# A change to a kernel

A Trainium2 kernel in raw Bass. Each change is traced through the code before it is run; then its result is given, and at the end why.

## The inputs

From the reference program:

~~~python
kernel_name = 'mk_flamingo_gated_d4_seqx_r8_5ed4c8'
~~~

The reference program's inputs, by name, type and shape:

~~~text
x: float32 [16, 128, 256]
ctx_2048: float32 [16, 128, 256]
g_xattn: float32 [4]
g_ffn: float32 [4]
L0_xattn_time_decay: float32 [256]
L0_xattn_time_first: float32 [256]
L0_ffn_input2: float32 [256, 256]
L0_ffn_scale: float32 []
L0_ffn_scale1: float32 []
L1_xattn_Wh: float32 [2, 128, 128]
L1_xattn_wg_w: float32 [256, 256]
L1_xattn_wo_w: float32 [256, 256]
L1_xattn_gn_gamma: float32 [256]
L1_xattn_gn_beta: float32 [256]
L1_ffn_gate_w: float32 [256, 32]
L1_ffn_wg: float32 [32, 256, 96]
L1_ffn_wu: float32 [32, 256, 96]
L1_ffn_wd: float32 [32, 96, 256]
L1_ffn_sg: float32 [256, 192]
L1_ffn_su: float32 [256, 192]
L1_ffn_sd: float32 [192, 256]
L2_ffn_gate_w: float32 [704, 256]
L2_ffn_up_w: float32 [704, 256]
L2_ffn_down_w: float32 [256, 704]
L2_ffn_gate_s: float32 [704]
L2_ffn_up_s: float32 [704]
L2_ffn_down_s: float32 [256]
L3_ffn_gate_w: float32 [1024, 256]
L3_ffn_gate_b: float32 [1024]
L3_ffn_val_w: float32 [1024, 256]
L3_ffn_val_b: float32 [1024]
L3_ffn_out_w: float32 [256, 1024]
L3_ffn_out_b: float32 [256]
~~~

## The kernel

This version passes the check below. Parts that the changes do not touch are left out, as marked.

~~~python
from contextlib import ExitStack
import concourse.bass as bass
from concourse import mybir
B, T, C = 16, 128, 256
P = 128
CH = C // P
GB = 4
NG = B // GB
W = GB * T
EPS = 1e-5
GN_EPS = 1e-3
F32 = mybir.dt.float32
# ... lines 13 to 17 left out
AX = mybir.AxisListType
class Steps:
    def __init__(self, eng, sem, base=0, guard=None):
        self.eng, self.sem, self.base, self.guard, self.n = eng, sem, base, guard, 0
    def on(self, ins):
        self.n += 1
        ins.then_inc(self.sem, 1)
    def __call__(self, ins):
        self.on(ins)
# ... lines 27 to 32 stand in the diff
        self.sems = []
        ctx.callback(self.clear)
# ... lines 35 to 42 left out
    def sem(self, name):
        s = self.ctx.enter_context(self.nc.semaphore(f"{self.name}_{name}"))
        self.sems.append(s.num)
        return s
    def sb(self, name, shape, dt=F32):
        return self.ctx.enter_context(self.nc.sbuf_tensor(f"{self.name}_{name}", shape, dt))
    def ps(self, name, shape, dt=F32):
        return self.ctx.enter_context(self.nc.psum_tensor(f"{self.name}_ps_{name}", shape, dt))
class Norm:
    GUESS = float(0x5F3759DF)
    def __init__(self, ph, stats, eps, scale=1.0):
        self.stats, self.eps, self.scale = stats, eps, scale
        self.mean = ph.sb("mean", [P, B])
        self.rstd = ph.sb("rstd", [P, B])
        self.t = ph.sb("norm_tmp", [P, 4, B])
        self.chain = ph.sem("norm_chain")
    def on_vector(self, nc, dve):
        step = Steps(dve, self.chain)
        s, y = self.stats, self.rstd[:]
        total, diff, var, a = (self.t[:, i] for i in range(4))
# ... lines 63 to 72 left out
        for _ in range(3):
            step(nc.vector.scalar_tensor_tensor(a, y, -0.5, y, ALU.mult, ALU.mult))
            step(nc.vector.tensor_tensor(a, a, var, ALU.mult))
            step(nc.vector.scalar_tensor_tensor(y, a, 1.5, y, ALU.add, ALU.mult))
        if self.scale != 1.0:
            step(nc.vector.tensor_scalar(y, y, self.scale, None, ALU.mult))
# ... lines 79 to 84 stand in the diff
    stats = ph.sem("stats")
    gates_in = ph.sb("gates_in", [P, 8])
    tanh_done = ph.sem("tanh_done")
    bf_done = ph.sem("ident_bf_done")
    with nc.Block() as block:
        @block.sync
        def _(sp):
            sp.dma_start(g.x[:], a["x"].rearrange("b t c -> t b c")).then_inc(loaded, 16)
            sp.dma_start(gates_in[:], a["gates"]).then_inc(loaded, 16)
            sp.dma_start(g.ident[:], a["ident"]).then_inc(loaded, 16)
            sp.wait_ge(loaded, 48)
        @block.scalar
        def _(act):
            act.wait_ge(loaded, 48)
            nc.scalar.activation(g.gates[:], gates_in[:], ACT.Tanh).then_inc(tanh_done, 1)
        @block.vector
# ... lines 101 to 109 stand in the diff
    decay_in = ph.sb("decay_in", [P, 2, CH])
    ch = ph.sb("ch", [P, 6, CH])
    decay = ph.sb("decay", [P, CH, W])
    xn = ph.sb("xn", [P, 2, GB, C])
# ... lines 114 to 119 left out
    sb = ph.sb("sb", [P, 2, CH, W])
# ... lines 121 to 128 left out
    setup = ph.sem("setup")
# ... lines 130 to 135 left out
    x_done = ph.sem("x_done")
    chain = ph.sem("chain")
# ... lines 138 to 143 left out
        def _(sp):
            sp.dma_start(decay_in[:], a["decay"]).then_inc(decay_loaded, 16)
            for k in range(2):
                sp.dma_start(v[:, k], v_dram[k]).then_inc(v_loaded[k], 16)
            with sp.Fori(1, NG // 2) as j:
                for k in range(2):
                    sp.wait_ge(x_done, (2 * j + k - 1) * GB)
                    sp.dma_start(v[:, k], v_dram[2 * j + k]).then_inc(v_loaded[k], 16)
# ... lines 152 to 166 left out
        def _(pool):
            with pool.Fori(0, NG // 2) as j:
                for k in range(2):
                    pool.wait_ge(e_ready, 2 * j + k + 1)
                    pool.wait_ge(v_loaded[k], 16 * j + 16)
                    nc.gpsimd.tensor_tensor(e1v[:, k], e1[:, k], v[:, k], ALU.mult)
                    nc.gpsimd.tensor_tensor(e2v[:, k], e2[:, k], v[:, k], ALU.mult).then_inc(ev_ready, 1)
# ... lines 174 to 232 left out
    ph = Phase(nc, ctx, "fp8")
    norm = Norm(ph, g.stats, EPS)
# ... lines 235 to 240 left out
    xn = ph.sb("xn", [P, 2, GB, C])
    power = ph.sb("power", [P, GB, C])
    q = ph.sb("q", [P, 2, GB, C], BF16)
    qt = ph.sb("qt", [P, 2, CH, W], BF16)
    psq = [ph.ps(f"q{i}", [P, CH, W], BF16) for i in range(2)]
    psy = [ph.ps(f"y{i}", [P, GB, C]) for i in range(2)]
    w_loaded = ph.sem("w_loaded")
    setup = ph.sem("setup")
    chain = ph.sem("chain")
    w_ready = ph.sem("w_ready")
    q_ready = ph.sem("q_ready")
    qt_made = ph.sem("qt_made")
    qt_ready = ph.sem("qt_ready")
    y_ready = ph.sem("y_ready")
    x_done = ph.sem("x_done")
# ... lines 256 to 263 left out
        def _(sp):
            sp.dma_start(w_in[:], a["fp8_w"]).then_inc(w_loaded, 16)
            sp.dma_start(scales[:], a["fp8_scales"]).then_inc(w_loaded, 16)
# ... lines 267 to 293 left out
        def _(act):
            with act.Fori(0, NG // 2) as j:
                for k in range(2):
                    act.wait_ge(qt_made, 2 * j + k + 1)
                    nc.scalar.copy(qt[:, k], psq[k][:]).then_inc(qt_ready, 1)
# ... lines 299 to 316 left out
RH = 2
def retention_scores_phase(nc, ctx, a, g):
    ph = Phase(nc, ctx, "scores")
    norm = Norm(ph, g.stats, EPS)
# ... lines 321 to 324 left out
    xn = ph.sb("xn", [P, GB, C])
    xt = ph.sb("xt", [P, CH, W])
    ct = ph.sb("ct", [P, 2, CH, W])
    qt = ph.sb("qt", [P, RH, W])
# ... lines 329 to 336 left out
    xt_made = ph.sem("xt_made")
# ... lines 338 to 340 left out
    q_ready = ph.sem("q_ready")
# ... lines 342 to 346 left out
    s_made = ph.sem("s_made")
    chain = ph.sem("chain")
# ... lines 349 to 351 left out
        def _(sp):
            sp.dma_start(wh[:], a["ret_wh"]).then_inc(w_loaded, 16)
            sp.dma_start(wg[:], a["ret_wg"]).then_inc(w_loaded, 16)
            sp.dma_start(mask[:], a["ret_mask"]).then_inc(w_loaded, 16)
            for k in range(2):
                sp.dma_start(ct[:, k], c_dram[k]).then_inc(c_loaded[k], 16)
            with sp.Fori(1, NG // 2) as j:
                for k in range(2):
                    sp.wait_ge(v_made, 2 * j + k - 1)
                    sp.dma_start(ct[:, k], c_dram[2 * j + k]).then_inc(c_loaded[k], 16)
# ... lines 362 to 380 left out
        def _(act):
            with act.Fori(0, NG) as n:
                act.wait_ge(xt_made, n + 1)
                nc.scalar.copy(xt[:], ps_a[:]).then_inc(xt_ready, 1)
                act.wait_ge(q_made, n + 1)
                nc.scalar.copy(qt[:], ps_b[:]).then_inc(q_ready, 1)
                act.wait_ge(w_made, n + 1)
                nc.scalar.activation(g.w[:, bass.ds(n * GB, GB)].rearrange("p b c -> p (b c)"),
                                     ps_c[:].rearrange("p a b -> p (a b)"), ACT.Relu).then_inc(w_ready, 1)
            act.wait_ge(w_ready, NG)
# ... lines 391 to 438 left out
    ph = Phase(nc, ctx, "ret")
# ... lines 440 to 444 left out
    norm = Norm(ph, ostats, GN_EPS)
    yt = ph.sb("yt", [P, 2, CH, W])
    yn = ph.sb("yn", [P, 2, GB, C])
    pso = [ph.ps(f"o{i}", [P, RH, GB, P]) for i in range(2)]
    psz = [ph.ps(f"z{i}", [P, GB, C]) for i in range(2)]
    w_loaded = ph.sem("w_loaded")
    o_made = ph.sem("o_made")
# ... lines 452 to 457 left out
    x_done = ph.sem("x_done")
    chain = ph.sem("chain")
# ... lines 460 to 464 left out
        def _(sp):
            sp.dma_start(wo[:], a["ret_wo"]).then_inc(w_loaded, 16)
            sp.dma_start(gamma[:], a["ret_gamma"]).then_inc(w_loaded, 16)
            sp.dma_start(beta[:], a["ret_beta"]).then_inc(w_loaded, 16)
        @block.scalar
        def _(act):
            with act.Fori(0, NG // 2) as j:
                for k in range(2):
                    act.wait_ge(o_made, 2 * j + k + 1)
                    dst = o[:, bass.ds((2 * j + k) * GB, GB)].rearrange("p b (h c) -> p h b c", h=RH)
                    nc.scalar.copy(dst, pso[k][:]).then_inc(o_ready, 1)
            with act.Fori(0, NG // 2) as j:
                for k in range(2):
                    act.wait_ge(yt_made, 2 * j + k + 1)
                    nc.scalar.copy(yt[:, k], pso[k][:].rearrange("p h b c -> p h (b c)")).then_inc(yt_ready, 1)
# ... lines 480 to 535 left out
    ph = Phase(nc, ctx, "keep")
# ... lines 537 to 544 left out
NE, TOP, FE, FS = 32, 6, 96, 192
CR = 2 * (NE + 1)
PADS = 8
def split_norm(nc, ctx, a, g, name, router):
    ph = Phase(nc, ctx, name)
    norm = Norm(ph, g.stats, EPS)
    xn = ph.sb("xn", [P, 2, GB, C])
# ... lines 552 to 554 left out
    xt_made = ph.sem("xt_made")
# ... lines 556 to 560 left out
        scores = ph.sb("scores", [P, 2, GB, NE + PADS])
        kept = ph.sb("kept", [P, 2, GB, NE + PADS])
        top = ph.sb("top", [P, GB, 8])
        total = ph.sb("total", [P, GB, 1])
# ... lines 565 to 571 left out
        passed = ph.sem("passed")
# ... lines 573 to 577 left out
        chain = ph.sem("chain")
# ... lines 579 to 582 left out
            def _(sp):
                sp.dma_start(gate_w[:], a["moe_gate_w"]).then_inc(w_loaded, 16)
# ... lines 585 to 643 left out
        def _(pool):
            with pool.Fori(0, NG // 2) as j:
                for k in range(2):
                    n = 2 * j + k
                    pool.wait_ge(high_ready, n + 1)
                    for h in range(CH):
                        nc.gpsimd.tensor_tensor(g.xl[:, h, bass.ds(n * W, W)], xt[:, k, h],
                                                g.xh[:, h, bass.ds(n * W, W)], ALU.subtract).then_inc(low_ready, 1)
            pool.wait_ge(low_ready, CH * NG)
# ... lines 653 to 678 left out
def gated_ffn(nc, ctx, a, g, name, groups, weights, gate, combine=None, scales=None):
    ph = Phase(nc, ctx, name)
# ... lines 681 to 686 left out
    hid = ph.sb("hid", [P, 2, W])
# ... lines 688 to 698 left out
    silu_ready = ph.sem("silu_ready")
    prod_ready = ph.sem("prod_ready")
    hid_ready = ph.sem("hid_ready")
# ... lines 702 to 704 left out
    x_done = ph.sem("x_done")
    stats_done = ph.sem("stats_done")
    chain = ph.sem("chain")
# ... lines 708 to 716 left out
        down = ph.sb("down", [P, C])
# ... lines 718 to 721 left out
    with nc.Block() as block:
# ... lines 723 to 767 left out
        def _(pool):
            split_low(pool, 0)
            for grp, n in enumerate(groups):
                if grp + 1 < len(groups):
                    split_low(pool, grp + 1)
                with pool.Fori(0, CHUNKS) as c:
                    for t in range(n):
                        idx = counts[grp] + n * c + t
                        pool.wait_ge(hid_h_ready, idx + 1)
                        nc.gpsimd.tensor_tensor(hid_l[:, t % 3], hid[:, t % 2], hid_h[:, t % 3],
                                                ALU.subtract).then_inc(hid_l_ready, 1)
        @block.vector
        def _(dve):
# ... lines 781 to 788 left out
            for grp, n in enumerate(groups):
# ... lines 790 to 793 left out
                with dve.Fori(0, CHUNKS) as c:
                    for t in range(n):
# ... lines 796 to 804 left out
                        else:
                            u = starts[grp] + t
                            nc.vector.scalar_tensor_tensor(hid[:, t % 2], psu[t % 2][:], unit[:, 1, u:u + 1],
                                                           silu[:, t % 2], ALU.mult, ALU.mult).then_inc(hid_ready, 1)
# ... lines 809 to 812 left out
                    if scales:
                        wide = down[:].rearrange("p (o c) -> p o c", o=1).to_broadcast([P, GB, C])
                        nc.vector.tensor_tensor(scaled[:], ys, wide, ALU.mult).then_inc(chain, 1)
                        dve.wait_ge(chain, CHUNKS * grp + c + 1)
                        nc.vector.tensor_tensor(xs, scaled[:], xs, ALU.add).then_inc(x_done, 1)
                    else:
# ... lines 819 to 827 stand in the diff
            for grp, n in enumerate(groups):
                wh, wl = high[grp % 2], low[grp % 2]
# ... lines 830 to 832 left out
                def up(c, t):
                    idx = counts[grp] + n * c + t
                    if t >= 2:
                        pe.wait_ge(hid_ready, idx - 1)
                    elif not (grp == 0):
                        pe.wait_ge(hid_ready, counts[grp] + n * c)
# ... lines 839 to 874 left out
    ph = Phase(nc, ctx, "exp")
# ... lines 876 to 883 left out
    ph = Phase(nc, ctx, "swi")
# ... lines 885 to 890 left out
HT = 8
BLK = 32
NBLK = P // BLK
NGRP = T // BLK
MAXROW = 3 * HT
SB = C // BLK
# ... lines 897 to 917 stand in the diff
    rstd_s = ph.sb("rstd_s", [P, B])
    sel_raw = ph.sb("sel_raw", [P, 2, NGRP, P])
# ... lines 920 to 922 left out
    kin = ph.sb("kin", [P, 2, NGRP, C])
# ... lines 924 to 926 left out
    vin = ph.sb("vin", [P, 2, HT, SB * NGRP])
# ... lines 928 to 930 left out
    qh = ph.sb("qh", [P, C], F32R)
# ... lines 932 to 935 left out
    prob = ph.sb("prob", [P, 4, 4 * C])
# ... lines 937 to 939 left out
    rec = ph.sb("rec", [P, 2 * NGRP, NBLK])
    vals = ph.sb("vals", [P, 2 * NGRP, NBLK, HT])
    at = ph.sb("at", [P, 2 * NGRP, NBLK, HT])
    psq = ph.ps("q", [P, 2, 2 * C])
    psm = ph.ps("m", [P, 4 * C])
    pss = ph.ps("s", [P, 4 * C])
    pso = ph.ps("o", [P, NGRP, C])
    const_loaded = ph.sem("const_loaded")
# ... lines 948 to 953 stand in the diff
    chain = ph.sem("chain")
    khi_ready = ph.sem("khi_ready")
# ... lines 956 to 959 left out
    q_ready = ph.sem("q_ready")
# ... lines 961 to 963 left out
    max_done = ph.sem("max_done")
    rows_made = ph.sem("rows_made")
    qm_ready = ph.sem("qm_ready")
    s_made = ph.sem("s_made")
    prob_ready = ph.sem("prob_ready")
    high_ready = ph.sem("high_ready")
    low_ready = {True: ph.sem("low_by_vector"), False: ph.sem("low_by_pool")}
    av_done = ph.sem("av_done")
# ... lines 972 to 974 left out
    xt_made = ph.sem("xt_made")
    x_done = ph.sem("x_done")
    NDVE = 6
# ... lines 978 to 993 left out
    with nc.Block() as block:
# ... lines 995 to 998 left out
            def load(b, k):
                sp.dma_start(kin[:, k], a["ca_k"][b]).then_inc(k_loaded[k], 16)
                sp.dma_start(vin[:, k], a["ca_v"][b]).then_inc(k_loaded[k], 16)
# ... lines 1002 to 1060 left out
        def _(dve):
# ... lines 1062 to 1071 left out
            def body(b, k):
# ... lines 1073 to 1114 left out
                for n in range(NS):
# ... lines 1116 to 1131 left out
                    if n == 3 and within(b + 1):
                        add_max(b + 1, other, 0)
                    if n == 6 and within(b + 1):
                        add_max(b + 1, other, 1)
                if step.n < NDVE:
# ... lines 1137 to 1145 stand in the diff
                def evacuate(pair):
                    act.wait_ge(av_done, NS * (b - 1) + 4 * pair + 4)
                    if not isinstance(b, int) or b >= 2:
                        act.wait_ge(ot_made, b - 1)
                    nc.scalar.copy(osb[:, 2 * pair:2 * pair + 2], pso[0:VC, 2 * pair:2 * pair + 2]).then_inc(
                        o_ready, 1)
                for n in range(NS):
                    if within(b):
                        act.wait_ge(s_made, NS * b + n + 1)
# ... lines 1155 to 1168 left out
        def _(pe):
            pe.wait_ge(const_ready, 1)
            def body(b, k):
# ... lines 1172 to 1244 left out
                for n in range(NS):
# ... lines 1246 to 1266 left out
                    if n == 7 and within(b - 1):
                        transpose_sums()
            pipeline(pe, -2, B + 1, B, 2, 2, body)
# ... lines 1270 to 1275 stand in the diff
    rstd_s = ph.sb("rstd_s", [P, B])
    hmask = ph.sb("hmask", [P, HH])
    tri_in = ph.sb("tri_in", [P, 4, T])
    tri = ph.sb("tri", [P, 4, T], BF16)
    kin = ph.sb("kin", [P, 2, CH, T])
    vin = ph.sb("vin", [P, 2, C])
# ... lines 1282 to 1307 stand in the diff
    s_made = ph.sem("s_made")
    max_done = ph.sem("max_done")
    s_ready = ph.sem("s_ready")
    prob_ready = ph.sem("prob_ready")
# ... lines 1312 to 1359 stand in the diff
            step = Steps(dve, setup)
            step(nc.vector.tensor_scalar(rstd_s[:], norm.rstd[:], float(HC) ** -0.5, None, ALU.mult))
            dve.wait_ge(const_loaded, 32)
            step(nc.vector.tensor_copy(tri[:], tri_in[:]))
# ... lines 1364 to 1444 stand in the diff
def bit_phase(nc, ctx, a, g):
    ph = Phase(nc, ctx, "bit")
    norm = Norm(ph, g.stats, EPS)
# ... lines 1448 to 1455 left out
    gw_row = ph.sb("gw_row", [P, 3])
    bias = [ph.sb(f"bias{i}", [P, HID]) for i in range(2)]
    out_bias = ph.sb("out_bias", [P, C])
    xn = ph.sb("xn", [P, 2, C])
    rnd = ph.sb("rnd", [P, 2, C])
    qx = ph.sb("qx", [P, 2, C], BF16)
    qxt = ph.sb("qxt", [P, 2, CH, T], BF16)
    sx = ph.sb("sx", [P, 2, 8])
    pre = ph.sb("pre", [P, 2, HID])
# ... lines 1465 to 1470 stand in the diff
    ps_t = ph.ps("t", [P, HB, T], BF16)
    ps_q = ph.ps("q", [P, CH, T], BF16)
    ps_g = ph.ps("g", [P, HID])
    ps_v = ph.ps("v", [P, HID])
    ps_y = ph.ps("y", [P, C])
    w_loaded = [ph.sem(f"w_loaded{i}") for i in range(2)]
    b_loaded = ph.sem("b_loaded")
    setup = ph.sem("setup")
# ... lines 1479 to 1482 left out
    chain = ph.sem("chain")
    q_ready = ph.sem("q_ready")
    qt_made = ph.sem("qt_made")
    qt_ready = ph.sem("qt_ready")
    gv_made = ph.sem("gv_made")
    pre_ready = ph.sem("pre_ready")
    silu_ready = ph.sem("silu_ready")
    h_ready = ph.sem("h_ready")
    ht_made = ph.sem("ht_made")
    ht_ready = ph.sem("ht_ready")
# ... lines 1493 to 1499 stand in the diff
            for n in range(3):
                if n == 2:
                    sp.wait_ge(w_free, 1)
                sp.dma_start(w_in[n % 2][:], a[names[n]]).then_inc(w_loaded[n % 2], 16)
            for n, name in enumerate(("bit_gate_b", "bit_val_b")):
                sp.dma_start(bias[n][:], a[name]).then_inc(b_loaded, 16)
            sp.dma_start(out_bias[:], a["bit_out_b"]).then_inc(b_loaded, 16)
            with sp.Fori(0, B) as b:
                sp.wait_ge(x_ready, b + 1)
# ... lines 1509 to 1515 left out
        def _(dve):
# ... lines 1517 to 1519 left out
            for n in range(3):
# ... lines 1521 to 1528 left out
                nc.vector.tensor_scalar(wq[n][:], w[:], MAGIC_ROUND, None, ALU.subtract).then_inc(w_free, 1)
                dve.wait_ge(w_free, n + 1)
            nc.vector.engine_nop().then_inc(w_ready, 1)
            dve.wait_ge(b_loaded, 48)
            def quantise(step, src, tmp, dst, n, k):
                m, inv, scale = (sx[:, k, 4 * n + i:4 * n + i + 1] for i in range(3))
                step(nc.vector.tensor_reduce(m, src, AX.X, ALU.max, apply_absolute_value=True))
                step(nc.vector.tensor_scalar(m, m, 1e-5, None, ALU.max))
                step(nc.vector.reciprocal(inv, m))
# ... lines 1538 to 1583 stand in the diff
                pe.wait_ge(sums_ready, n + 1)
                nc.tensor.matmul(ps_y[:, n:n + 1], ones[:], sums[:, n:n + 1], start=True, stop=True).then_inc(
                    sums_made, 1)
# ... lines 1587 to 1629 stand in the diff
    with nc.Block() as block:
        @block.sync
        def _(sp):
            sp.dma_start(g.out.rearrange("b t c -> t b c"), g.x[:]).then_inc(stored, 16)
            sp.wait_ge(stored, 16)
# ... lines 1635 to 1646 left out
        g.stats = whole.sb("stats", [P, B, 6])
        g.gates = whole.sb("gates", [P, 8])
        g.ident = whole.sb("ident", [P, P])
        g.ident_bf = whole.sb("ident_bf", [P, P], BF16)
# ... lines 1651 to 1729 left out
    tri = np.where(np.arange(T)[None, :] > np.arange(T)[:, None], -1e30, 0.0).astype(np.float32)
# ... lines 1731 to 1750 left out
~~~

## The check

Each version is built for the chip and then run in the instruction-level simulator with its race detector on. The run must end, and the outputs must be finite and agree with the reference within bounds. A version can fail by a data race, a semaphore race, a deadlock, NaN or inf, wrong values, a read of memory that it has not written, or a refusal by the build. The simulator fills memory that was never written with NaN and refuses most reads of bytes that still belong to an earlier tile. The race detector takes semaphore waits and drains, with what follows from them, as order. Queue order serves between TensorE's matmuls and transposes, except in the row-tile case below; on another engine it does not order a compute instruction's write after an earlier compute instruction's read, whatever the distance. It also counts as data races, when nothing orders them, two engines on one PSUM bank and 32-partition quadrant, reads included; two matmuls from different row tiles of one tiling mode into one bank and quadrant; and two Pool instructions in which different Q7 cores both read or both write the same 16 partitions, the cores being counted from each operand's start partition. A wait on an engine's compute instruction covers its earlier compute instructions. Most reads of SBUF or PSUM bytes last written under another tensor's name are refused, padding included.

## Change 1, to the kernel above

~~~diff
--- before.py
+++ after.py
@@ -27,6 +27,21 @@
         self.eng.wait_ge(self.sem, self.base + self.n)
         if self.guard:
             self.eng.sem_inc(self.guard, 1)
+def wait(eng, sem, value):
+    if not isinstance(value, int) or value > 0:
+        eng.wait_ge(sem, value)
+def pipeline(eng, first, last, count, behind, ahead, body):
+    lo = behind
+    rounds = (count - ahead - lo) // 2
+    for b in range(first, lo):
+        body(b, b % 2)
+    with eng.Fori(0, rounds) as j:
+        for i in range(2):
+            body(2 * j + (lo + i), (lo + i) % 2)
+    for b in range(lo + 2 * rounds, last + 1):
+        body(b, b % 2)
+def within(b):
+    return not isinstance(b, int) or 0 <= b < B
 class Phase:
     def __init__(self, nc, ctx, name):
         self.nc, self.ctx, self.name = nc, ctx, name
@@ -79,6 +94,11 @@
     def apply(self, nc, out, x, b):
         return nc.vector.tensor_scalar(out, x[:, b], self.mean[:, bass.ds(b, 1)], self.rstd[:, bass.ds(b, 1)],
                                        ALU.subtract, ALU.mult)
+def row_stats(nc, dve, g, done):
+    with dve.Fori(0, B // 4) as j:
+        for i in range(4):
+            nc.vector.bn_stats(g.stats[:, 4 * j + i], g.x[:, 4 * j + i]).then_inc(done, 1)
+    dve.wait_ge(done, B)
 def load_phase(nc, ctx, a, g):
     ph = Phase(nc, ctx, "load")
     loaded = ph.sem("loaded")
@@ -101,9 +121,7 @@
         def _(dve):
             dve.wait_ge(loaded, 48)
             nc.vector.tensor_copy(g.ident_bf[:], g.ident[:]).then_inc(bf_done, 1)
-            with dve.Fori(0, B) as b:
-                nc.vector.bn_stats(g.stats[:, b], g.x[:, b]).then_inc(stats, 1)
-            dve.wait_ge(stats, B)
+            row_stats(nc, dve, g, stats)
 def wkv_phase(nc, ctx, a, g):
     ph = Phase(nc, ctx, "wkv")
     norm = Norm(ph, g.stats, EPS)
@@ -819,9 +837,7 @@
                         nc.vector.scalar_tensor_tensor(xs, ys, g.gates[:, gate:gate + 1], xs, ALU.mult,
                                                        ALU.add).then_inc(x_done, 1)
             dve.wait_ge(x_done, 1 + CHUNKS * len(groups))
-            with dve.Fori(0, B) as b:
-                nc.vector.bn_stats(g.stats[:, b], g.x[:, b]).then_inc(stats_done, 1)
-            dve.wait_ge(stats_done, B)
+            row_stats(nc, dve, g, stats_done)
         @block.tensor
         def _(pe):
             pe.sem_inc(down_done, 1)
@@ -897,21 +913,6 @@
 VC = (NBLK + 1) * 2 * HT
 NS = 2 * NGRP
 ON_VECTOR = (3, 7)
-def wait(eng, sem, value):
-    if not isinstance(value, int) or value > 0:
-        eng.wait_ge(sem, value)
-def pipeline(eng, first, last, count, behind, ahead, body):
-    lo = behind
-    rounds = (count - ahead - lo) // 2
-    for b in range(first, lo):
-        body(b, b % 2)
-    with eng.Fori(0, rounds) as j:
-        for i in range(2):
-            body(2 * j + (lo + i), (lo + i) % 2)
-    for b in range(lo + 2 * rounds, last + 1):
-        body(b, b % 2)
-def within(b):
-    return not isinstance(b, int) or 0 <= b < B
 def channel_attention_phase(nc, ctx, a, g):
     ph = Phase(nc, ctx, "ca")
     norm = Norm(ph, g.stats, EPS)
@@ -948,6 +949,7 @@
     k_loaded = [ph.sem(f"k_loaded{i}") for i in range(2)]
     setup = ph.sem("setup")
     const_ready = ph.sem("const_ready")
+    stats_done = ph.sem("stats_done")
     passed = ph.sem("passed")
     zeros_ready = ph.sem("zeros_ready")
     pool_chain = ph.sem("pool_chain")
@@ -1137,9 +1139,7 @@
                     dve.sem_inc(chain, NDVE - step.n)
             pipeline(dve, -2, B + 1, B, 2, 2, body)
             dve.wait_ge(x_done, B)
-            with dve.Fori(0, B) as b:
-                nc.vector.bn_stats(g.stats[:, b], g.x[:, b]).then_inc(setup, 1)
-            dve.wait_ge(setup, step.n + B)
+            row_stats(nc, dve, g, stats_done)
         @block.scalar
         def _(act):
             def body(b, k):
@@ -1270,6 +1270,8 @@
 HEADS = 16
 HC = C // HEADS
 HH = P // HC
+QH = HH // 2
+NQ = HEADS // QH
 def causal_attention_phase(nc, ctx, a, g):
     ph = Phase(nc, ctx, "causal")
     norm = Norm(ph, g.stats, EPS)
@@ -1282,26 +1284,27 @@
     kz = [ph.sb(f"kz{i}", [P, CH, HH, T]) for i in range(2)]
     vz = [ph.sb(f"vz{i}", [P, HEADS, P]) for i in range(2)]
     q = ph.sb("q", [P, C])
-    qt = ph.sb("qt", [P, CH, T])
+    qt = [ph.sb(f"qt{i}", [P, CH, T]) for i in range(2)]
     s = ph.sb("s", [P, 2, HH, T])
     mx = ph.sb("mx", [P, 2, HH, 1])
-    prob = ph.sb("prob", [P, 2, HH, T])
-    total = ph.sb("total", [P, HEADS, 1])
+    prob = [ph.sb(f"prob{i}", [P, HEADS, T]) for i in range(2)]
+    total = ph.sb("total", [P, 2, HEADS, 1])
     rec = ph.sb("rec", [P, HEADS, 1])
-    pt = ph.sb("pt", [P, 2, HH, T])
+    pt = ph.sb("pt", [P, HEADS, T])
     ot = ph.sb("ot", [P, CH, T])
     out = ph.sb("out", [P, HEADS, HC])
-    psq = ph.ps("q", [P, 2, C])
+    psq = ph.ps("q", [P, C])
     pss = [ph.ps(f"s{i}", [P, HH, T]) for i in range(2)]
-    psp = ph.ps("p", [P, HH, T])
+    psp = [ph.ps(f"p{i}", [P, QH, T]) for i in range(2)]
     pso = ph.ps("o", [P, CH, T])
     const_loaded = ph.sem("const_loaded")
     kv_loaded = [ph.sem(f"kv_loaded{i}") for i in range(2)]
     setup = ph.sem("setup")
+    stats_done = ph.sem("stats_done")
     const_ready = ph.sem("const_ready")
     passed = ph.sem("passed")
-    pool_chain = ph.sem("pool_chain")
-    kv_ready = ph.sem("kv_ready")
+    kz_steps = ph.sem("kz_steps")
+    vz_steps = ph.sem("vz_steps")
     q_ready = ph.sem("q_ready")
     qt_made = ph.sem("qt_made")
     qt_ready = ph.sem("qt_ready")
@@ -1312,48 +1315,49 @@
     total_done = ph.sem("total_done")
     pt_made = ph.sem("pt_made")
     pt_ready = ph.sem("pt_ready")
-    o_made = ph.sem("o_made")
+    av_done = ph.sem("av_done")
     ot_ready = ph.sem("ot_ready")
     xt_made = ph.sem("xt_made")
+    x_done = ph.sem("x_done")
     chain = ph.sem("chain")
-    NPOOL = HH + 2
-    NDVE = 4
-    AHEAD = 3
+    NDVE = 2
     with nc.Block() as block:
         @block.sync
         def _(sp):
             sp.dma_start(hmask[:], a["causal_hmask"]).then_inc(const_loaded, 16)
             sp.dma_start(tri_in[:], a["causal_tri"]).then_inc(const_loaded, 16)
             k_dram = a["ctx_t"].rearrange("h p (b t) -> b p h t", t=T)
-            def load(b, k):
+            def body(b, k):
+                wait(sp, kz_steps, HH * (b - 1))
+                sp.sem_inc(passed, 1)
+                wait(sp, vz_steps, CH * (b - 1))
+                sp.sem_inc(passed, 1)
                 sp.dma_start(kin[:, k], k_dram[b]).then_inc(kv_loaded[k], 16)
                 sp.dma_start(vin[:, k], a["ctx"][b]).then_inc(kv_loaded[k], 16)
-            for k in range(2):
-                load(k, k)
-            with sp.Fori(1, B // 2) as j:
-                for k in range(2):
-                    sp.wait_ge(kv_ready, 2 * j + k - 1)
-                    load(2 * j + k, k)
+            pipeline(sp, 0, B - 1, B, 2, 0, body)
         @block.gpsimd
         def _(pool):
             pool.wait_ge(const_loaded, 32)
             pool.wait_ge(const_ready, 1)
-            with pool.Fori(0, B // 2) as j:
-                step = Steps(pool, pool_chain, 2 * NPOOL * j, guard=passed)
-                for k in range(2):
-                    pool.wait_ge(kv_loaded[k], 32 * j + 32)
-                    pool.wait_ge(o_made, AHEAD + 2 * j + k - 1)
+            def body(b, k):
+                other = (k + 1) % 2
+                if within(b + 1):
+                    wait(pool, av_done, NQ * b)
+                    pool.sem_inc(passed, 1)
+                    for h in range(CH):
+                        cols = vz[other][:, h * HH:(h + 1) * HH].rearrange("p i c -> p (i c)")
+                        diag = bass.AP(cols.tensor, cols.offset, [list(cols.ap[0]), [P + HC, HH], [1, HC]])
+                        nc.gpsimd.tensor_scalar(
+                            diag, vin[:, other, h * P:(h + 1) * P].rearrange("p (i c) -> p i c", c=HC), 1.0, 0.0,
+                            ALU.mult, ALU.add).then_inc(vz_steps, 1)
+                if within(b + 2):
+                    pool.wait_ge(kv_loaded[k], 16 * (b + 2 - k) + 32)
+                    wait(pool, s_made, CH * (b + 1))
                     pool.sem_inc(passed, 1)
                     for i in range(HH):
-                        step(nc.gpsimd.tensor_scalar(kz[k][:, :, i], kin[:, k], hmask[:, i:i + 1], 1.0, ALU.mult,
-                                                     ALU.mult))
-                    for h in range(CH):
-                        cols = vz[k][:, h * HH:(h + 1) * HH].rearrange("p i c -> p (i c)")
-                        diag = bass.AP(cols.tensor, cols.offset, [list(cols.ap[0]), [P + HC, HH], [1, HC]])
-                        step(nc.gpsimd.tensor_scalar(
-                            diag, vin[:, k, h * P:(h + 1) * P].rearrange("p (i c) -> p i c", c=HC), 1.0, 0.0,
-                            ALU.mult, ALU.add))
-                    pool.sem_inc(kv_ready, 1)
+                        nc.gpsimd.tensor_scalar(kz[k][:, :, i], kin[:, k], hmask[:, i:i + 1], 1.0, ALU.mult,
+                                                ALU.mult).then_inc(kz_steps, 1)
+            pipeline(pool, -2, B, B, 1, 2, body)
         @block.vector
         def _(dve):
             norm.on_vector(nc, dve)
@@ -1364,81 +1368,132 @@
             for i in range(2):
                 step(nc.vector.memset(vz[i][:], 0.0))
             nc.vector.engine_nop().then_inc(const_ready, 1)
-            with dve.Fori(0, B // 2) as j:
-                step = Steps(dve, chain, 2 * NDVE * j)
-                for k in range(2):
-                    b = 2 * j + k
-                    nc.vector.tensor_scalar(q[:], g.x[:, b], norm.mean[:, bass.ds(b, 1)], rstd_s[:, bass.ds(b, 1)],
-                                            ALU.subtract, ALU.mult).then_inc(q_ready, 1)
-                    for h in range(CH):
-                        dve.wait_ge(s_made, CH * b + h + 1)
-                        nc.vector.tensor_reduce(mx[:, h], pss[h][:], AX.X, ALU.max).then_inc(max_done, 1)
-                        dve.wait_ge(max_done, CH * b + h + 1)
-                        nc.vector.tensor_tensor(s[:, h], pss[h][:], mx[:, h].to_broadcast([P, HH, T]),
-                                                ALU.subtract).then_inc(s_ready, 1)
-                    for h in range(CH):
-                        dve.wait_ge(prob_ready, CH * b + h + 1)
-                        nc.vector.tensor_reduce(total[:, h * HH:(h + 1) * HH], prob[:, h], AX.X,
-                                                ALU.add).then_inc(total_done, 1)
-                    dve.wait_ge(total_done, CH * b + CH)
-                    step(nc.vector.reciprocal(rec[:], total[:]))
-                    dve.wait_ge(xt_made, b + 1)
-                    step(nc.vector.tensor_tensor(out[:], psq[:, 1].rearrange("p (i c) -> p i c", c=HC),
+            def body(b, k):
+                step = Steps(dve, chain, NDVE * (b + 2))
+                other = (k + 1) % 2
+                def shift(h):
+                    n = CH * (b + 1) + h
+                    dve.wait_ge(s_made, n + 1)
+                    nc.vector.tensor_reduce(mx[:, h], pss[h][:], AX.X, ALU.max).then_inc(max_done, 1)
+                    dve.wait_ge(max_done, n + 1)
+                    wait(dve, prob_ready, n + 1 - CH)
+                    nc.vector.tensor_tensor(s[:, h], pss[h][:], mx[:, h].to_broadcast([P, HH, T]),
+                                            ALU.subtract).then_inc(s_ready, 1)
+                def add_up(batch, i, h):
+                    dve.wait_ge(prob_ready, CH * batch + h + 1)
+                    nc.vector.tensor_reduce(total[:, i, h * HH:(h + 1) * HH], prob[i][:, h * HH:(h + 1) * HH], AX.X,
+                                            ALU.add).then_inc(total_done, 1)
+                if within(b):
+                    add_up(b, k, 1)
+                if within(b + 2):
+                    wait(dve, qt_made, b + 2)
+                    nc.vector.tensor_scalar(q[:], g.x[:, b + 2], norm.mean[:, bass.ds(b + 2, 1)],
+                                            rstd_s[:, bass.ds(b + 2, 1)], ALU.subtract, ALU.mult).then_inc(q_ready, 1)
+                if within(b + 1):
+                    shift(0)
+                if within(b - 1):
+                    n = b - 1
+                    dve.wait_ge(total_done, CH * b)
+                    step(nc.vector.reciprocal(rec[:], total[:, other]))
+                    dve.wait_ge(xt_made, b)
+                    step(nc.vector.tensor_tensor(out[:], psq[:].rearrange("p (i c) -> p i c", c=HC),
                                                  rec[:].to_broadcast([P, HEADS, HC]), ALU.mult))
-                    step(nc.vector.scalar_tensor_tensor(g.x[:, b], out[:].rearrange("p i c -> p (i c)"),
-                                                        g.gates[:, 3:4], g.x[:, b], ALU.mult, ALU.add))
-                    step(nc.vector.bn_stats(g.stats[:, b], g.x[:, b]))
+                    nc.vector.scalar_tensor_tensor(g.x[:, n], out[:].rearrange("p i c -> p (i c)"), g.gates[:, 3:4],
+                                                   g.x[:, n], ALU.mult, ALU.add).then_inc(x_done, 1)
+                if within(b + 1):
+                    shift(1)
+                    add_up(b + 1, other, 0)
+                if step.n < NDVE:
+                    dve.sem_inc(chain, NDVE - step.n)
+            pipeline(dve, -2, B, B, 1, 2, body)
+            dve.wait_ge(x_done, B)
+            row_stats(nc, dve, g, stats_done)
         @block.scalar
         def _(act):
-            with act.Fori(0, B // 2) as j:
-                for k in range(2):
-                    b = 2 * j + k
-                    act.wait_ge(qt_made, b + 1)
-                    nc.scalar.copy(qt[:], psq[:, 0].rearrange("p (h t) -> p h t", t=T)).then_inc(qt_ready, 1)
-                    for h in range(CH):
-                        act.wait_ge(s_ready, CH * b + h + 1)
-                        nc.scalar.activation(prob[:, h], s[:, h], ACT.Exp).then_inc(prob_ready, 1)
-                    for h in range(CH):
-                        act.wait_ge(pt_made, CH * b + h + 1)
-                        nc.scalar.copy(pt[:, h], psp[:]).then_inc(pt_ready, 1)
-                    act.wait_ge(o_made, AHEAD + b + 1)
+            def body(b, k):
+                other = (k + 1) % 2
+                def exponential(h):
+                    n = CH * (b + 1) + h
+                    act.wait_ge(s_ready, n + 1)
+                    wait(act, pt_made, NQ * (b - 1) + 2 * h + 2)
+                    wait(act, total_done, CH * (b - 1) + h + 1)
+                    nc.scalar.activation(prob[other][:, h * HH:(h + 1) * HH], s[:, h], ACT.Exp).then_inc(prob_ready, 1)
+                def transposed(u):
+                    act.wait_ge(pt_made, NQ * b + u + 1)
+                    wait(act, av_done, NQ * (b - 1) + u + 1)
+                    nc.scalar.copy(pt[:, u * QH:(u + 1) * QH], psp[u % 2][:]).then_inc(pt_ready, 1)
+                if within(b - 1):
+                    act.wait_ge(av_done, NQ * b)
+                    wait(act, xt_made, b - 1)
                     nc.scalar.copy(ot[:], pso[:]).then_inc(ot_ready, 1)
+                for h in range(CH):
+                    if within(b):
+                        transposed(2 * h)
+                        transposed(2 * h + 1)
+                    if h == 1 and within(b + 2):
+                        act.wait_ge(qt_made, b + 3)
+                        nc.scalar.copy(qt[k][:], psq[:].rearrange("p (h t) -> p h t", t=T)).then_inc(qt_ready, 1)
+                    if within(b + 1):
+                        exponential(h)
+            pipeline(act, -2, B, B, 1, 2, body)
         @block.tensor
         def _(pe):
             pe.wait_ge(const_ready, 1)
-            pe.sem_inc(o_made, AHEAD)
-            with pe.Fori(0, B // 2) as j:
-                for k in range(2):
-                    b = 2 * j + k
-                    pe.wait_ge(q_ready, b + 1)
+            def body(b, k):
+                other = (k + 1) % 2
+                def scores(h):
+                    if h == 0:
+                        pe.wait_ge(qt_ready, b + 2)
+                        pe.wait_ge(kz_steps, HH * (b + 2))
+                    wait(pe, s_ready, CH * b + h + 1)
+                    for m in range(2):
+                        dst = pss[h][:, 4 * m:4 * m + 4]
+                        nc.tensor.matmul(dst, g.ident_bf[:], tri[:], start=True, stop=False)
+                        ins = nc.tensor.matmul(dst, qt[other][:, h], kz[other][:, h, 4 * m:4 * m + 4], start=False,
+                                               stop=True)
+                    ins.then_inc(s_made, 1)
+                def transposes(u):
+                    pe.wait_ge(prob_ready, CH * b + u // 2 + 1)
+                    wait(pe, pt_ready, NQ * b + u - 1)
+                    pe.sem_inc(passed, 1)
+                    for i in range(QH):
+                        ins = nc.tensor.transpose(psp[u % 2][:, i], prob[k][:, u * QH + i], g.ident[:])
+                    ins.then_inc(pt_made, 1)
+                def values(batch, i, u):
+                    pe.wait_ge(pt_ready, NQ * batch + u + 1)
+                    if u == 0:
+                        pe.wait_ge(vz_steps, CH * (batch + 1))
+                        wait(pe, ot_ready, batch)
+                    for m in range(QH):
+                        head = u * QH + m
+                        ins = nc.tensor.matmul(pso[:, u // 2], vz[i][:, head], pt[:, head], start=(head % HH == 0),
+                                               stop=(head % HH == HH - 1))
+                    ins.then_inc(av_done, 1)
+                for u in range(NQ):
+                    if within(b):
+                        transposes(u)
+                    if u % 2 == 0 and within(b + 1):
+                        scores(u // 2)
+                    if u and within(b):
+                        values(b, k, u - 1)
+                    if u == 1 and within(b - 1):
+                        pe.wait_ge(ot_ready, b)
+                        wait(pe, qt_ready, b + 2 if within(b + 1) else B)
+                        pe.sem_inc(passed, 1)
+                        for h in range(CH):
+                            ins = nc.tensor.transpose(psq[:, h * P:(h + 1) * P], ot[:, h], g.ident[:])
+                        ins.then_inc(xt_made, 1)
+                if within(b):
+                    values(b, k, NQ - 1)
+                if within(b + 2):
+                    pe.wait_ge(q_ready, b + 3)
+                    wait(pe, qt_ready, b + 2)
+                    wait(pe, x_done, b)
+                    pe.sem_inc(passed, 1)
                     for h in range(CH):
-                        ins = nc.tensor.transpose(psq[:, 0, h * T:(h + 1) * T], q[:, h * P:(h + 1) * P], g.ident[:])
+                        ins = nc.tensor.transpose(psq[:, h * T:(h + 1) * T], q[:, h * P:(h + 1) * P], g.ident[:])
                     ins.then_inc(qt_made, 1)
-                    pe.wait_ge(qt_ready, b + 1)
-                    pe.wait_ge(kv_ready, b + 1)
-                    for h in range(CH):
-                        for m in range(2):
-                            dst = pss[h][:, 4 * m:4 * m + 4]
-                            nc.tensor.matmul(dst, g.ident_bf[:], tri[:], start=True, stop=False)
-                            ins = nc.tensor.matmul(dst, qt[:, h], kz[k][:, h, 4 * m:4 * m + 4], start=False, stop=True)
-                        ins.then_inc(s_made, 1)
-                    for h in range(CH):
-                        pe.wait_ge(prob_ready, CH * b + h + 1)
-                        if h:
-                            pe.wait_ge(pt_ready, CH * b + h)
-                        for i in range(HH):
-                            ins = nc.tensor.transpose(psp[:, i], prob[:, h, i], g.ident[:])
-                        ins.then_inc(pt_made, 1)
-                    for h in range(CH):
-                        pe.wait_ge(pt_ready, CH * b + h + 1)
-                        for i in range(HH):
-                            ins = nc.tensor.matmul(pso[:, h], vz[k][:, h * HH + i], pt[:, h, i], start=(i == 0),
-                                                   stop=(i == HH - 1))
-                    ins.then_inc(o_made, 1)
-                    pe.wait_ge(ot_ready, b + 1)
-                    for h in range(CH):
-                        ins = nc.tensor.transpose(psq[:, 1, h * P:(h + 1) * P], ot[:, h], g.ident[:])
-                    ins.then_inc(xt_made, 1)
+            pipeline(pe, -2, B, B, 1, 2, body)
 HID = 4 * C
 HB = HID // P
 MAGIC_ROUND = 1.5 * 2.0 ** 23
@@ -1465,6 +1520,7 @@
     act_g = ph.sb("act_g", [P, 2, HID])
     val = ph.sb("val", [P, 2, HID])
     hid = ph.sb("hid", [P, 2, HID])
+    rnd_h = ph.sb("rnd_h", [P, HID])
     qh = ph.sb("qh", [P, 2, HID], BF16)
     qht = ph.sb("qht", [P, 2, HB, T], BF16)
     y = ph.sb("y", [P, 2, C])
@@ -1493,7 +1549,11 @@
     y_made = ph.sem("y_made")
     x_ready = ph.sem("x_ready")
     stored = ph.sem("stored")
-    NDVE = 17
+    val_ready = ph.sem("val_ready")
+    biased = ph.sem("biased")
+    sx_ready = ph.sem("sx_ready")
+    hid_ready = ph.sem("hid_ready")
+    NDVE = 15
     with nc.Block() as block:
         @block.sync
         def _(sp):
@@ -1538,46 +1598,64 @@
                 step(nc.vector.tensor_scalar(inv, inv, 127.0, None, ALU.mult))
                 step(nc.vector.tensor_scalar(tmp, src, inv, MAGIC_ROUND, ALU.mult, ALU.add))
                 return nc.vector.tensor_scalar(dst, tmp, MAGIC_ROUND, 127.0, ALU.subtract, ALU.min)
-            with dve.Fori(0, B // 2) as j:
-                step = Steps(dve, chain, 2 * NDVE * j)
-                for k in range(2):
-                    b = 2 * j + k
-                    step(norm.apply(nc, xn[:, k], g.x, b))
-                    quantise(step, xn[:, k], rnd[:, k], qx[:, k], 0, k).then_inc(q_ready, 1)
-                    step(nc.vector.tensor_tensor(sx[:, k, 2:3], sx[:, k, 0:1], gw_row[:, 0:1], ALU.mult))
-                    step(nc.vector.tensor_tensor(sx[:, k, 3:4], sx[:, k, 0:1], gw_row[:, 1:2], ALU.mult))
-                for k in range(2):
-                    b = 2 * j + k
+            def body(b, k):
+                step = Steps(dve, chain, NDVE * (b + 2))
+                other = (k + 1) % 2
+                if within(b):
                     dve.wait_ge(gv_made, b + 1)
-                    step(nc.vector.scalar_tensor_tensor(val[:, k], ps_v[:], sx[:, k, 3:4], bias[1][:], ALU.mult,
-                                                        ALU.add))
                     nc.vector.scalar_tensor_tensor(pre[:, k], ps_g[:], sx[:, k, 2:3], bias[0][:], ALU.mult,
                                                    ALU.add).then_inc(pre_ready, 1)
-                    dve.wait_ge(silu_ready, b + 1)
-                    step(nc.vector.tensor_tensor(hid[:, k], act_g[:, k], val[:, k], ALU.mult))
-                    quantise(step, hid[:, k], pre[:, k], qh[:, k], 1, k).then_inc(h_ready, 1)
-                    step(nc.vector.tensor_tensor(sx[:, k, 6:7], sx[:, k, 4:5], gw_row[:, 2:3], ALU.mult))
-                for k in range(2):
-                    b = 2 * j + k
-                    dve.wait_ge(y_made, b + 1)
+                if within(b - 1):
+                    dve.wait_ge(hid_ready, b)
+                    quantise(step, hid[:, other], rnd_h[:], qh[:, other], 1, other).then_inc(h_ready, 1)
+                    step.on(nc.vector.tensor_tensor(sx[:, other, 6:7], sx[:, other, 4:5], gw_row[:, 2:3], ALU.mult))
+                if within(b + 2):
+                    step(norm.apply(nc, xn[:, k], g.x, b + 2))
+                    quantise(step, xn[:, k], rnd[:, k], qx[:, k], 0, k).then_inc(q_ready, 1)
+                    wait(dve, val_ready, b + 1)
+                    step.on(nc.vector.tensor_tensor(sx[:, k, 2:3], sx[:, k, 0:1], gw_row[:, 0:1], ALU.mult))
+                    nc.vector.tensor_tensor(sx[:, k, 3:4], sx[:, k, 0:1], gw_row[:, 1:2], ALU.mult).then_inc(
+                        sx_ready, 1)
+                if within(b - 2):
+                    dve.wait_ge(y_made, b - 1)
                     step(nc.vector.scalar_tensor_tensor(y[:, k], ps_y[:], sx[:, k, 6:7], out_bias[:], ALU.mult,
                                                         ALU.add))
-                    nc.vector.scalar_tensor_tensor(g.x[:, b], y[:, k], g.gates[:, 7:8], g.x[:, b], ALU.mult,
+                    nc.vector.scalar_tensor_tensor(g.x[:, b - 2], y[:, k], g.gates[:, 7:8], g.x[:, b - 2], ALU.mult,
                                                    ALU.add).then_inc(x_ready, 1)
+                if step.n < NDVE:
+                    dve.sem_inc(chain, NDVE - step.n)
+            pipeline(dve, -2, B + 1, B, 2, 2, body)
         @block.scalar
         def _(act):
-            with act.Fori(0, B // 2) as j:
-                for k in range(2):
-                    act.wait_ge(qt_made, 2 * j + k + 1)
-                    nc.scalar.copy(qxt[:, k], ps_q[:]).then_inc(qt_ready, 1)
-                for k in range(2):
-                    b = 2 * j + k
+            def body(b, k):
+                other = (k + 1) % 2
+                if within(b):
+                    act.wait_ge(gv_made, b + 1)
+                    act.wait_ge(sx_ready, b + 1)
+                    wait(act, hid_ready, b - 1)
+                    nc.scalar.activation(val[:, k], ps_v[:], ACT.Copy, scale=sx[:, k, 3:4]).then_inc(val_ready, 1)
                     act.wait_ge(pre_ready, b + 1)
                     nc.scalar.activation(act_g[:, k], pre[:, k], ACT.Silu).then_inc(silu_ready, 1)
-                for k in range(2):
-                    b = 2 * j + k
-                    act.wait_ge(ht_made, b + 1)
-                    nc.scalar.copy(qht[:, k], ps_t[:]).then_inc(ht_ready, 1)
+                if within(b - 1):
+                    act.wait_ge(ht_made, b)
+                    wait(act, y_made, b - 2)
+                    nc.scalar.copy(qht[:, other], ps_t[:]).then_inc(ht_ready, 1)
+                if within(b + 2):
+                    act.wait_ge(qt_made, b + 3)
+                    wait(act, gv_made, b + 1)
+                    nc.scalar.copy(qxt[:, k], ps_q[:]).then_inc(qt_ready, 1)
+            pipeline(act, -2, B, B, 1, 2, body)
+        @block.gpsimd
+        def _(pool):
+            pool.wait_ge(b_loaded, 48)
+            def body(b, k):
+                pool.wait_ge(val_ready, b + 1)
+                nc.gpsimd.tensor_tensor(val[:, k], val[:, k], bias[1][:], ALU.add).then_inc(biased, 1)
+                pool.wait_ge(silu_ready, b + 1)
+                pool.wait_ge(biased, b + 1)
+                wait(pool, h_ready, b - 1)
+                nc.gpsimd.tensor_tensor(hid[:, k], act_g[:, k], val[:, k], ALU.mult).then_inc(hid_ready, 1)
+            pipeline(pool, 0, B - 1, B, 2, 0, body)
         @block.tensor
         def _(pe):
             for n in range(3):
@@ -1587,43 +1665,39 @@
             pe.wait_ge(w_ready, 1)
             gate_w, val_w = (wq[n][:].rearrange("p (h n) -> p h n", n=HID) for n in range(2))
             out_w = wq[2][:].rearrange("p (h n) -> p h n", n=C)
-            with pe.Fori(0, B // 2) as j:
-                for k in range(2):
-                    b = 2 * j + k
-                    pe.wait_ge(q_ready, b + 1)
-                    if k:
-                        pe.wait_ge(qt_ready, b)
-                    for h in range(CH):
-                        ins = nc.tensor.transpose(ps_q[:, h], qx[:, k, h * P:(h + 1) * P], g.ident_bf[:])
-                    ins.then_inc(qt_made, 1)
-                for k in range(2):
-                    b = 2 * j + k
-                    pe.wait_ge(qt_ready, b + 1)
-                    if k:
-                        pe.wait_ge(silu_ready, b)
+            def body(b, k):
+                other = (k + 1) % 2
+                if within(b + 1):
+                    pe.wait_ge(qt_ready, b + 2)
+                    wait(pe, pre_ready, b + 1)
+                    wait(pe, val_ready, b + 1)
                     for dst, w in ((ps_g, gate_w), (ps_v, val_w)):
                         for m in range(2):
                             cols = slice(m * HID // 2, (m + 1) * HID // 2)
                             for h in range(CH):
-                                ins = nc.tensor.matmul(dst[:, cols], qxt[:, k, h], w[:, h, cols], start=(h == 0),
+                                ins = nc.tensor.matmul(dst[:, cols], qxt[:, other, h], w[:, h, cols], start=(h == 0),
                                                        stop=(h == CH - 1))
                     ins.then_inc(gv_made, 1)
-                    if k:
-                        down(nc, pe, 2 * j, 0, h_ready, ht_ready, ht_made, y_made, ps_t, ps_y, qh, qht, out_w, g,
-                             x_ready)
-                down(nc, pe, 2 * j, 1, h_ready, ht_ready, ht_made, y_made, ps_t, ps_y, qh, qht, out_w, g, x_ready)
-def down(nc, pe, first, k, h_ready, ht_ready, ht_made, y_made, ps_t, ps_y, qh, qht, out_w, g, x_ready):
-    b = first + k
-    pe.wait_ge(h_ready, b + 1)
-    for i in range(HB):
-        ins = nc.tensor.transpose(ps_t[:, i], qh[:, k, i * P:(i + 1) * P], g.ident_bf[:])
-    ins.then_inc(ht_made, 1)
-    pe.wait_ge(ht_ready, b + 1)
-    if k:
-        pe.wait_ge(x_ready, b)
-    for i in range(HB):
-        ins = nc.tensor.matmul(ps_y[:], qht[:, k, i], out_w[:, i], start=(i == 0), stop=(i == HB - 1))
-    ins.then_inc(y_made, 1)
+                if within(b - 1):
+                    pe.wait_ge(h_ready, b)
+                    wait(pe, ht_ready, b - 1)
+                    for i in range(HB):
+                        ins = nc.tensor.transpose(ps_t[:, i], qh[:, other, i * P:(i + 1) * P], g.ident_bf[:])
+                    ins.then_inc(ht_made, 1)
+                if within(b + 2):
+                    pe.wait_ge(q_ready, b + 3)
+                    wait(pe, qt_ready, b + 2)
+                    for h in range(CH):
+                        ins = nc.tensor.transpose(ps_q[:, h], qx[:, k, h * P:(h + 1) * P], g.ident_bf[:])
+                    ins.then_inc(qt_made, 1)
+                if within(b - 1):
+                    pe.wait_ge(ht_ready, b)
+                    wait(pe, x_ready, b - 1)
+                    for i in range(HB):
+                        ins = nc.tensor.matmul(ps_y[:], qht[:, other, i], out_w[:, i], start=(i == 0),
+                                               stop=(i == HB - 1))
+                    ins.then_inc(y_made, 1)
+            pipeline(pe, -2, B, B, 1, 2, body)
 def store_phase(nc, ctx, a, g):
     ph = Phase(nc, ctx, "store")
     stored = ph.sem("stored")
~~~

### Trace

1. The hunks in order.
- `wait`, `pipeline` and `within` move up unchanged.
- `row_stats` is new and replaces four-fold the `bn_stats` loops in load, gated_ffn and channel attention (new semaphore `stats_done`).
- Causal: `QH = 4`, `NQ = 4`; `qt`, `prob`, `total` doubled, `psq` halved, `psp` split in two; `kz_steps`/`vz_steps` replace `kv_ready`, `av_done` replaces `o_made`; all engine bodies become pipelines.
- Bit: `rnd_h`, four semaphores, `NDVE = 15`, a Pool block, pipelined bodies; `down` removed.

2. `row_stats`: `Fori(0, 4)` with four per trip gives j=0: 0..3, j=3: 12..15, sixteen increments, and `wait_ge(done, B)`. Before it, each caller waits: `loaded` 48, `x_done` 1+CHUNKS·groups, `x_done` B. Each `done` semaphore carries only these increments. Sound.

3. Pipeline trips. `(-2, B, B, 1, 2)`: rounds = 13//2 = 6, so bodies -2..0, loop 1..12, tail 13..16. `(sp, 0, B-1, B, 2, 0)`: bodies 0, 1, loop 2..15. `(-2, B+1, B, 2, 2)`: -2..1, 2..13, 14..17. In loops `within` is always true, and the indices b+2 ≤ 15 and b-1 ≥ 0 (b-2 ≥ 0 for the one with behind 2) stay valid.

4. PSUM in causal: `psq` 1 KiB, `pss` 2 × 4 KiB, `psp` 2 × 2 KiB, `pso` 1 KiB. By whole banks: 1+4+2+1 = 8, which is all of them, the old count too. Would `pss` straddle if `psq` took only 1 KiB? In bit, a 512-byte `ps_q` already precedes `ps_g`, whose matmuls are full 2 KiB halves, and it passes; one matmul must stay in one bank, so allocation goes by banks.

5. Loads. SP b=2 waits `kz_steps` 8 and `vz_steps` 2: `kz(0)` and `vz(0)` have read slot 0. Pool's `16 * (b + 2 - k) + 32` gives 32, 32, 64, 64 for batches 0..3, the full total of both DMAs each time, so no partial count is used. `vz(b+1)` reads `vin[:, other]`, whose load was awaited one body earlier. Its overwrite of `vz[other]` waits `av_done` 4b, values through b-1. `kz[k]` waits `s_made` 2(b+1), scores through b. Both closed.

6. The shared `psq` bank. Body b: PE's `xt` for b-1 waits `qt_ready` b+2, so ACT has copied q(b+1). DVE reads after `xt_made` b. PE's q(b+2) waits `x_done` b, so that read is done; ACT copies after `qt_made` b+3. At b=15 the count is B=16, and at b=14 it is 16. No two engines meet there.

7. `psp`, `pss`, `pso`. `transposes(u)` waits `pt_ready` 4b+u-1, the copy of u-2 from the same tile; at b=0 the values -1 and 0 are ints and skipped. `scores(h)` waits `s_ready` 2b+h+1, so both DVE reads of `pss[h]` are done. `values` u=0 waits `ot_ready` b. Does head 8's `start` spoil heads 0-7? It clears only bits and comes after their last accumulate, so the data stays.

8. SBUF reuse on DVE and ACT. `mx[h]` is rewritten after `add_up(b, k, 1)` waited `prob_ready` 2b+2, which follows both old `s_ready`. `s[h]` waits `prob_ready` n-1. `prob[other]` waits `pt_made` 4(b-1)+2h+2 and `total_done` 2(b-1)+h+1; DVE emits sums in that order: (0,0), (0,1), (1,0). `pt` waits `av_done`, `ot` waits `xt_made`. `qt[k]` follows `qt_made` b+3, an increment later than scores(b) on PE. `out` is rewritten after the next reciprocal's chain wait.

9. Deadlock, middle body b. DVE issues q(b+2), then `shift(0)` needs PE u=0; PE needs ACT's `pt_ready` from b-1. `values(0)` needs ACT `transposed(0)`, which precedes `exponential(0)`. `xt` needs `ot_ready` b, ACT's first act. ACT's `qt` copy needs PE's body end, which needs `transposed(3)` (earlier on ACT) and `x_done` b (DVE before `shift(1)`). `exponential(1)` comes last and needs `shift(1)`. No cycle.

10. Chain counts. Causal has two steps or a pad of 2. Bit: 5+1 for h, 1+5+1 for q, 1 for y is 14, against 15; `dve.sem_inc(chain, NDVE - step.n)` adds the missing 1. At b=-2 a `step.on` is unawaited before the pad of 8; can the pad satisfy a later wait instead? The next wait is 16 = 7+8+1, every increment issued so far, so no substitute exists.

11. Bit buffers. `pre[k]` (b) over silu b-2: DVE waited `hid_ready` b-1 in the body before, and Pool's hid follows silu. `sx[k,3]` waits `val_ready` b+1; `sx[k,2]` is covered by chain waits. `val`/`act_g` wait `hid_ready` b-1; `hid` waits `h_ready` b-1; `qh` is covered by `y_made` b-2. `rnd_h` is overwritten only after later chain waits.

12. Bit PSUM: `ps_g`/`ps_v` wait `pre_ready` and `val_ready` b+1, `ps_q` waits `qt_ready` b+2, `ps_t` waits `ht_ready` b-1, `ps_y` waits `x_ready` b-1. Pool touches only SBUF, as required. ACT's Copy with a `[P,1]` scale matches the Trainium skill's ScalarE page on pointer scale operands.

13. Bit progress: DVE pre(b) needs gv(b) from PE body b-1; ACT val(b), silu(b) follow; Pool hid(b) feeds DVE body b+1; PE issues q(b+2) before awaiting `ht_ready` b. No cycle.

14. One odd value: ACT's `wait(act, y_made, b - 2)` with behind 1 has, on the first loop trip, b=1, so a register value of -1, which `isinstance` does not filter. As a signed compare it holds at once; as an unsigned one it would hang. The old `AHEAD` offset kept such a value positive. The Trainium skill does not say which compare applies, so this stays a risk, not a finding. Other loop waits are ≥ 0.

15. Weighing: no unordered access, miscounted semaphore or wait cycle is shown. The riskiest access is the shared `psq`, closed by `wait(pe, x_done, b)` and the `qt_ready` wait. The remaining doubt is the -1 in step 14. The forecast is a pass.

Verdict before the run: it passes the check (chance of passing: 64 in 100).

### Result

The version failed with a data race.

~~~text
PsumBankConflict: PSUM bank conflict (core 0): PE WRITE(causal_ps_q) and the earlier DVE READ(causal_ps_q) both use PSUM bank 0, partitions 0-31, and nothing orders them: the earlier instruction is DVE instruction #1388 and engine PE is only synchronized with DVE instructions through #1384.
Prior Instruction I-8230 : DVE TensorTensor wait:S[causal_xt_made]>=15 out=[dt.float32@causal_out_set:[[256, 128], [1, 256]]] in=[dt.float32@causal_ps_q_set:[[256, 128], [1, 256]], dt.float32@causal_rec_set:[[16, 128], [1, 16], [0, 16]]] op=AluOpType.mult  update:S[causal_chain]++1
Current Instruction I-9013 :  PE Matmult out=[dt.float32@causal_ps_q_set:[[256, 128], [1, 128]]] in=[dt.float32@all_ident_set:[[128, 128], [1, 128]], dt.float32@causal_ot_set:[[256, 128], [1, 128]]] start_tensor_calc=True stop_tensor_calc=True is_transpose=True tile_size=(128, 128) tile_position=(0, 0) 
~~~

## Trying a fix

The message names a PE transpose of `ot` into `psq` and an earlier DVE read that waited `xt_made` 15, that is batch 14 in DVE body 15. The writer is therefore PE body 16, for batch 15. Its waits are `ot_ready` 16 and `qt_ready` 16, and neither follows that read. In middle bodies the preceding `wait(pe, x_done, b)` closes this, but it stands under `within(b + 2)` and last runs at body 13. Body 15 is still covered through `shift(1)` of body 14, `s_ready` and `prob_ready`; in DVE body 15 no shift follows the read. Step 6 overlooked this when it split the write from its guard. The repair must supply `x_done` b-1 at the transposes into `psq` themselves, where it holds in every body. Step 14's register value of -1 is also removed: `y_made` b-1 is incremented on PE before the `ht_made` b already awaited.

~~~diff
--- before.py
+++ after.py
@@ -1480,4 +1480,5 @@
                         pe.wait_ge(ot_ready, b)
                         wait(pe, qt_ready, b + 2 if within(b + 1) else B)
+                        wait(pe, x_done, b - 1)
                         pe.sem_inc(passed, 1)
                         for h in range(CH):
@@ -1639,5 +1640,5 @@
                 if within(b - 1):
                     act.wait_ge(ht_made, b)
-                    wait(act, y_made, b - 2)
+                    wait(act, y_made, b - 1)
                     nc.scalar.copy(qht[:, other], ps_t[:]).then_inc(ht_ready, 1)
                 if within(b + 2):
~~~

At body 16 PE now waits `x_done` 15, whose increment follows the read of batch 14. DVE body 15 needs only `xt_made` 15 and `total_done` 30, both earlier, so no cycle arises; in the loop the count was already awaited. The `y_made` change asks for a value reached before `ht_made` b, and is 0 on the first trip. The main risk is the bit phase, which had not yet run when the first fault stopped the check. Chance of passing: 84 in 100.

The patched version passed the check.

The run confirms the `x_done` wait as a cure; it was not run on a chip. At body 16 the wait also covers the gated addition that follows the read, which the bank itself does not need. The same wait for `x_done` 15 at the end of PE body 15 would also serve. "through `shift(1)` of body 14, `s_ready` and `prob_ready`": the transposes before that write wait `prob_ready` 31; `s_ready` 32 reaches PE through `ot_ready` 15. "needs only": DVE body 15 also waits `prob_ready` 32. The `y_made` hunk was not tested alone.

## Why change 1 failed

The PSUM page of the Trainium skill calls a TensorE write and a VectorE read in one bank and quadrant at once an error with wrong data, so a wait has to order the two. In the first kernel `psq` was also a single bank, but PE waited `q_ready` b+1 before each batch, and DVE issued that q after its previous `psq` read. Whether the two would meet in time on a chip was not run; a long chain of work separates them.

The trace in hindsight. Step 6 went wrong. "PE's q(b+2) waits `x_done` b, so that read is done" holds only while a q(b+2) exists, and "At b=15 the count is B=16, and at b=14 it is 16" checks ACT's counter and says nothing of DVE. "No two engines meet there" was assumed for the tail, and step 15 repeats the error when it calls the shared `psq` closed by these two waits. Step 3 listed tail bodies 13 to 16, but body 16 was never walked.

Step 14's register value of -1 stays open: the failing run stopped in the causal phase, and the patched version waits `y_made` b - 1, which is 0 on the first loop trip. No run shows what -1 would have done.

To carry over. When a pipelined kernel reuses one PSUM bank, walk every drain body, the last one included, and name, for each write, the wait that covers the other engine's last read. A wait inside a `within(b + 2)` block last runs in body B - 3, here 13, and is gone from every body after it.
